# A change to a kernel

A Trainium2 kernel in raw Bass. Each change is traced through the code before it is run; then its result is given, and at the end why.

## The inputs

From the reference program:

~~~python
kernel_name = 'mk_decoder_preln_d1_seqx_r8_e6a80b'
~~~

The reference program's inputs, by name, type and shape:

~~~text
x: float32 [8, 128, 256]
ctx_2048: float32 [8, 128, 256]
L0_attn_wq_codes: float32 [256, 2048]
L0_attn_wq_scales: float32 [8, 2048]
L0_attn_bq: float32 [2048]
L0_attn_wk_codes: float32 [256, 2048]
L0_attn_wk_scales: float32 [8, 2048]
L0_attn_bk: float32 [2048]
L0_attn_wv_codes: float32 [256, 2048]
L0_attn_wv_scales: float32 [8, 2048]
L0_attn_bv: float32 [2048]
L0_attn_wo_codes: float32 [2048, 256]
L0_attn_wo_scales: float32 [64, 256]
L0_attn_bo: float32 [256]
L0_xattn_time_decay: float32 [256]
L0_xattn_time_first: float32 [256]
L0_ffn_W1: float32 [7, 256, 256]
L0_ffn_Wg: float32 [7, 256, 256]
L0_ffn_W2: float32 [7, 256, 256]
L0_ffn_Ws1: float32 [256, 256]
L0_ffn_Wsg: float32 [256, 256]
L0_ffn_Ws2: float32 [256, 256]
L0_ffn_gate_w: float32 [256, 7]
L0_ffn_gate_b: float32 [7]
L0_ffn_biases: float32 [7]
~~~

## The kernel

This version passes the check below. Parts that the changes do not touch are left out, as marked.

~~~python
from contextlib import ExitStack
import concourse.bass as bass
from concourse import mybir
F32 = mybir.dt.float32
F32R = mybir.dt.float32r
ALU = mybir.AluOpType
ACT = mybir.ActivationFunctionType
AX = mybir.AxisListType
P = 128
NB, S, D = 8, 128, 256
HALF = 4
T = HALF * S
NH, DH = 16, 128
KT = D // P
NE, TOPK = 7, 3
EXP = NE + 1
BLK = 32
STEPS = 2 * NH
UNITS = 2 * EXP
PW = KT * 3 * 2 * DH
OW = 2 * D
HW = KT * 2 * D
SEG = S + 1
EPS = 1e-5
EMPTY = -1e38
RESET = -2e38
SCALE = float(DH) ** -0.5
C_BQ, C_BK, C_BV, C_DECAY, C_FIRST, C_GATE = 0, NH, 2 * NH, 3 * NH, 3 * NH + KT, 3 * NH + 2 * KT
C_ALL = C_GATE + KT * NE
R_BO, R_GB, R_BIAS = 0, D, D + NE
R_ALL = D + 2 * NE
PASSES = ((0, 0), (0, 1), (1, 0))
def need(eng, sem, count):
    if not (isinstance(count, int) and count <= 0):
        eng.wait_ge(sem, count)
def live(i, n):
    return not isinstance(i, int) or 0 <= i < n
STAGES = {
# ... lines 39 to 44 left out
EARLY = ("stats_a", "norm_a", "keys_T", "k_copy")
ATTENTION_AT = {0: (36, 36), 1: (40, 44)}
EXPERTS_AT = {2: (8, 8), 3: (12, 14)}
GATE_PARTS = (2, 7, 6)
GATE_STEPS = sum(GATE_PARTS)
def beside(table, clock, stages, now):
    for pr, starts in table.items():
        for name, stage in stages.items():
            if STAGES[name][clock] + starts[name not in EARLY] == now:
                stage(pr)
def beside_attention(stages, m, s):
    beside(ATTENTION_AT, 0, stages, 2 * m + s)
def beside_experts(stages, u, s):
    beside(EXPERTS_AT, 1, stages, 4 * u + s)
def decoder_layer(nc, x_in, ctx_in, wqkv, sqkv, wo, so, wup, wdown, consts, rows, out):
    with ExitStack() as stack:
        def sb(name, shape, dt=F32):
            return stack.enter_context(nc.sbuf_tensor(name, shape, dt))
        def bank(name):
            return stack.enter_context(nc.psum_tensor(name, [P, 512], F32))
        def sem(name):
            return stack.enter_context(nc.semaphore(name))
        x = sb("x", [P, NB, D])
        ctxT = sb("ctxT", [P, KT, NB * S])
        cst = sb("cst", [P, C_ALL])
        row = sb("row", [P, R_ALL])
        ident = sb("ident", [P, P])
        xnT = [[sb(f"xnT{h}{s}", [P, KT, T], F32R) for s in "hl"] for h in range(2)]
        x3T = [[sb(f"x3T{h}{s}", [P, KT, T], F32R) for s in "hl"] for h in range(2)]
        w_st = [sb(f"w_st{i}", [P, PW]) for i in range(2)]
        s_st = [sb(f"s_st{i}", [P, PW]) for i in range(2)]
        wo_st = [sb(f"wo_st{i}", [P, OW]) for i in range(2)]
        so_st = [sb(f"so_st{i}", [P, OW]) for i in range(2)]
        w_s = [[sb(f"w_s{i}{s}", [P, PW], F32R) for s in "hl"] for i in range(2)]
        wo_s = [[sb(f"wo_s{i}{s}", [P, OW], F32R) for s in "hl"] for i in range(2)]
        q_s = [sb(f"q{s}", [P, T], F32R) for s in "hl"]
        k_s = [sb(f"k{s}", [P, T], F32R) for s in "hl"]
        v_sb = [sb(f"v{i}", [P, HALF, 2 * DH]) for i in range(2)]
        e_sb = sb("e_sb", [P, HALF, S])
        pn = sb("pn", [P, HALF, S])
        pT = sb("pT", [P, HALF, S])
        o_s = [sb(f"o{s}", [P, 4, T], F32R) for s in "hl"]
        mx, nmx, rsum, rinv = (sb(n, [P, HALF]) for n in ("mx", "nmx", "rsum", "rinv"))
        st, mv, veps, rstd, lnx = [], [], [], [], []
        for i in range(2):
            st.append(sb(f"st{i}", [P, 2, 6]))
# ... lines 91 to 111 left out
        hp = sb("hp", [P, 2, T])
        q_ps, k_ps, v_ps, s_ps, t_ps, o_ps, w_ps, aux = (
            bank(n) for n in ("q_ps", "k_ps", "v_ps", "s_ps", "t_ps", "o_ps", "w_ps", "aux"))
        h1_ps, hg_ps, y_ps = [q_ps, v_ps], [k_ps, s_ps], [o_ps, w_ps]
        x_in_s = [sem(f"x_in{i}") for i in range(3)]
        first_in, first_mul, first_hi, first_lo = (
            [sem(f"first_{n}{c}") for c in "qkv"] for n in ("in", "mul", "hi", "lo"))
        cst_in, row_in, ctx_in_s = sem("cst_in"), sem("row_in"), sem("ctx_in")
        w_in = [sem(f"w_in{i}") for i in range(2)]
        wo_in = [sem(f"wo_in{i}") for i in range(2)]
        stored = sem("stored")
        w_mul, w_hi, w_lo, wo_mul, wo_hi, wo_lo = (sem(n) for n in (
            "w_mul", "w_hi", "w_lo", "wo_mul", "wo_hi", "wo_lo"))
        q_psum, k_psum, v_psum, s_psum, t_psum, o_psum, wo_psum = (sem(n) for n in (
            "q_psum", "k_psum", "v_psum", "s_psum", "t_psum", "o_psum", "wo_psum"))
        q_hi, k_hi, q_lo, k_lo, v_cp, e_done, pt_cp, o_hi, o_lo = (sem(n) for n in (
            "q_hi", "k_hi", "q_lo", "k_lo", "v_cp", "e_done", "pt_cp", "o_hi", "o_lo"))
        s_max, n_max, r_inv, p_norm, wo_add = (sem(n) for n in (
            "s_max", "n_max", "r_inv", "p_norm", "wo_add"))
        ln_st, ln_mv, ln_ve, ln_rs, ln_x = ([sem(f"{n}_{a}") for a in "ab"] for n in (
            "ln_st", "ln_mv", "ln_ve", "ln_rs", "ln_x"))
        ln_T = sem("ln_T")
        xn_hi, xn_lo, x_bo = sem("xn_hi"), sem("xn_lo"), sem("x_bo")
        idn, consts_done, pads, wneg_s, dec_s = (sem(n) for n in (
            "idn", "consts_done", "pads", "wneg", "dec"))
        k_cp, uk_cp, p_scan, t_cp, q_max, d12_sub, d34_sub, e12_exp, e34_exp, v_mul, a_scan, b_scan = (sem(n) for n in (
            "k_cp", "uk_cp", "p_scan", "t_cp", "q_max", "d12_sub", "d34_sub", "e12_exp", "e34_exp", "v_mul", "a_scan", "b_scan"))
        n1_s, n2_s, d1_s, num_s, den_s, rec_s, y_s, y_psum, x2_s = (sem(n) for n in (
            "n1", "n2", "d1", "num_s", "den_s", "rec_s", "y_s", "y_psum", "x2_s"))
        x3_psum, x3_cp, x3_hi, x3_lo, lg_psum, lg_s = (sem(n) for n in (
            "x3_psum", "x3_cp", "x3_hi", "x3_lo", "lg_psum", "lg_s"))
        g_step, g_exp, g_done = sem("g_step"), sem("g_exp"), sem("g_done")
        h1_psum, hg_psum, sl_s, h_s, h_hi, y2_psum, acc = (sem(n) for n in (
            "h1_psum", "hg_psum", "sl_s", "h_s", "h_hi", "y2_psum", "acc"))
        h_lo = [sem(f"h_lo{mt}") for mt in range(2)]
        def qkv(i, s, kt, mat, a, b):
            at = (mat * KT + kt) * 2 * DH
            return w_s[i][s][:, at + a:at + b]
        def by_block(scales):
            rows_, n = scales.shape
            return scales.rearrange("b (o n) -> b o n", o=1).broadcast_to([rows_, BLK, n])
        def matrix(t, mat):
            return t[:, mat * PW // 3:(mat + 1) * PW // 3]
        def up(i, s, kt, mat, mt):
            at = (kt * 2 + mat) * D + mt * P
            return w_s[i][s][:, at:at + P]
        def seg(t, i=0):
            return t[:, i * 2 * KT:(i + 1) * 2 * KT, 1:SEG]
        def before(t, i=0):
            return t[:, i * 2 * KT:(i + 1) * 2 * KT, 0:S]
        def flat(t, i=0):
            return t[:, i * 2 * KT:(i + 1) * 2 * KT, :].rearrange("p s t -> p (s t)")
        def b_bank(pr):
            return aux if pr < 2 else t_ps
        block = stack.enter_context(nc.Block())
        @block.sync
        def _(sp):
            def load_w(p, i, g):
                need(sp, w_lo, p - 2)
                sp.dma_start(w_st[i][:], wqkv[g]).then_inc(w_in[i], 16)
                sp.dma_start(s_st[i][:], by_block(sqkv[g])).then_inc(w_in[i], 16)
            def load_wo(p, i, g):
                need(sp, wo_lo, p - 1)
                sp.dma_start(wo_st[i][:], wo[g]).then_inc(wo_in[i], 16)
                sp.dma_start(so_st[i][:], by_block(so[g])).then_inc(wo_in[i], 16)
            def load_up(u, i, e):
                need(sp, w_lo, NH + u - 2)
                sp.dma_start(w_st[i][:, 0:HW], wup[e]).then_inc(w_in[i], 16)
            def load_down(u, i, e):
                need(sp, wo_lo, NH + u - 1)
                sp.dma_start(wo_st[i][:], wdown[e]).then_inc(wo_in[i], 16)
            sp.dma_start(x[:, 0:2, :], x_in[:, 0:2, :]).then_inc(x_in_s[0], 16)
            for mat in range(3):
                sp.dma_start(matrix(w_st[0], mat), matrix(wqkv[0], mat)).then_inc(first_in[mat], 16)
                if mat:
                    sp.dma_start(matrix(s_st[0], mat), by_block(matrix(sqkv[0], mat))).then_inc(first_in[mat], 16)
            load_wo(0, 0, 0)
            load_w(1, 1, 1)
# ... lines 190 to 193 left out
                def two_pairs(t):
                    for k in range(2):
                        load_w(8 * h + 2 * t + 2 + k, k, 2 * t + 2 + k)
                        load_wo(8 * h + 2 * t + 1 + k, (1 + k) % 2, 2 * t + 1 + k)
# ... lines 198 to 210 left out
            for h in range(2):
# ... lines 212 to 215 left out
                if h == 0:
# ... lines 217 to 219 left out
                    load_down(8, 0, 0)
                else:
                    load_down(15, 1, 7)
            sp.wait_ge(acc, 2 * EXP)
            sp.dma_start(out[:, 0:HALF, :], x[:, 0:HALF, :]).then_inc(stored, 16)
            for bb in range(2):
                sp.wait_ge(acc, 4 * EXP - 1 + bb)
                b = HALF + 2 * bb
                sp.dma_start(out[:, b:b + 2, :], x[:, b:b + 2, :]).then_inc(stored, 16)
            sp.wait_ge(stored, 3 * 16)
        @block.gpsimd
        def _(pool):
            def mul_w(p, i, it):
                need(pool, w_in[i], 32 * (it + i))
                pool.tensor_tensor(w_st[i][:], w_st[i][:], s_st[i][:], ALU.mult).then_inc(w_mul, 1)
            def lo_w(p, i, n=PW):
                need(pool, w_hi, p)
                pool.tensor_tensor(w_s[i][1][:, 0:n], w_st[i][:, 0:n], w_s[i][0][:, 0:n].bitcast(F32),
                                   ALU.subtract).then_inc(w_lo, 1)
            def mul_wo(p, i, it):
                need(pool, wo_in[i], 32 * (it + 1))
                pool.tensor_tensor(wo_st[i][:], wo_st[i][:], so_st[i][:], ALU.mult).then_inc(wo_mul, 1)
            def lo_wo(p, i):
                need(pool, wo_hi, p + 1)
                pool.tensor_tensor(wo_s[i][1][:], wo_st[i][:], wo_s[i][0][:].bitcast(F32),
                                   ALU.subtract).then_inc(wo_lo, 1)
            def rstd_of(a, k):
                need(pool, ln_ve[a], k + 1)
                need(pool, ln_x[a], k)
                pool.tensor_tensor(rstd[a][:], veps[a][:], mhalf[:], ALU.pow).then_inc(ln_rs[a], 1)
            def add_bo(pr, b):
                need(pool, ln_x[0], pr + 1)
                if pr == 0:
                    pool.wait_ge(row_in, 16)
                bo = row[:, R_BO:R_BO + D].rearrange("p (o d) -> p o d", o=1).broadcast_to([P, 2, D])
                pool.tensor_tensor(x[:, b:b + 2, :], x[:, b:b + 2, :], bo, ALU.add).then_inc(x_bo, 1)
            def exponents(pr):
                need(pool, q_max, pr + 1)
                need(pool, t_cp, pr + 1)
                need(pool, e34_exp, pr)
                pool.tensor_tensor(seg(dd, 2), seg(dd, 2), seg(pp), ALU.subtract)
                pool.tensor_tensor(seg(dd, 3), seg(kp[pr % 2]), seg(pp), ALU.subtract).then_inc(d34_sub, 1)
            def value_products(pr):
                b = 2 * pr
                if pr == 0:
                    pool.wait_ge(ctx_in_s, 16)
                need(pool, e12_exp, pr + 1)
                need(pool, y_psum, pr)
                for ct in range(KT):
                    v = ctxT[:, ct, b * S:(b + 2) * S].rearrange("p (b t) -> p b t", b=2)
                    i = pool.tensor_tensor(num[:, 2 * ct:2 * ct + 2, :],
                                           ee[:, 2 * KT + 2 * ct:2 * KT + 2 * ct + 2, 1:SEG], v, ALU.mult)
                i.then_inc(n2_s, 1)
            def state_products(pr):
                need(pool, a_scan, pr + 1)
                pool.tensor_tensor(uk[pr][:], seg(ee, 0), before(ap), ALU.mult).then_inc(n1_s, 1)
                need(pool, b_scan, pr + 1)
                need(pool, rec_s, 2 * pr)
                pool.tensor_tensor(den[:], seg(ee, 0), before(bp), ALU.mult).then_inc(d1_s, 1)
            def lo_x3(pr):
                h, c = pr // 2, 2 * S * (pr % 2)
                need(pool, x3_hi, pr + 1)
                pool.tensor_tensor(x3T[h][1][:, :, c:c + 2 * S], x3f[:],
                                   x3T[h][0][:, :, c:c + 2 * S].bitcast(F32),
                                   ALU.subtract).then_inc(x3_lo, 1)
# ... lines 285 to 293 left out
            rstd_of(0, 1)
            pool.wait_ge(first_in[2], 32)
            v0 = matrix(w_st[0], 2)
            pool.tensor_tensor(v0, v0, matrix(s_st[0], 2), ALU.mult).then_inc(first_mul[2], 1)
            pool.wait_ge(first_hi[2], 1)
            pool.tensor_tensor(matrix(w_s[0][1], 2), v0, matrix(w_s[0][0], 2).bitcast(F32),
                               ALU.subtract).then_inc(first_lo[2], 1)
            mul_wo(0, 0, 0)
            mul_w(1, 1, 0)
            def wo_splits(p, k, it):
                lo_wo(p - 1, k)
                if live(p, NH):
                    mul_wo(p, (1 + k) % 2, it + k)
            def turn(it, sides=None):
                for k in range(2):
                    p = 2 * it + 1 + k
                    lo_w(p, (1 + k) % 2, HW if isinstance(p, int) and p == NH else PW)
                    wo_first = not (isinstance(p, int) and p == 1)
                    if wo_first:
                        wo_splits(p, k, it)
                    if sides:
                        sides(4 * it + 2 * k, 0)
                        sides(4 * it + 2 * k, 1)
                    if live(p + 1, NH):
                        mul_w(p + 1, k % 2, it + 1)
                    if not wo_first:
                        wo_splits(p, k, it)
                    if sides:
                        sides(4 * it + 2 * k + 1, 0)
                        sides(4 * it + 2 * k + 1, 1)
            def first_norms(m, s):
                if (m, s) == (1, 0):
                    rstd_of(0, 2)
                elif (m, s) == (2, 1):
                    rstd_of(0, 3)
                elif s == 1 and m % 2:
                    add_bo(m // 2, 2 * (m // 2))
            def half_1_bias(m, s):
                if m in (NH, NH + 1) and s == 1:
                    add_bo(2 + m - NH, HALF + 2 * (m - NH))
            stages = {
                "stats_a": lambda pr: rstd_of(0, 4 + pr), "exponents": exponents, "value_products": value_products,
                "state_products": state_products,
                "add_y": lambda pr: rstd_of(1, pr), "x3_split": lo_x3,
            }
            turn(0, first_norms)
            with pool.Fori(1, 4) as it:
                turn(it)
            for t in range(4, 8):
                turn(t, lambda m, s: (half_1_bias(m, s), beside_attention(stages, m, s)))
            def lo_h(u, k):
                need(pool, h_hi, 2 * u + 2)
                pool.tensor_tensor(o_s[1][:, 2 * k + 1, :], hp[:, 1, :], o_s[0][:, 2 * k + 1, :].bitcast(F32),
                                   ALU.subtract).then_inc(h_lo[1], 1)
            def unit(u, k, sides=None):
                if live(u - 1, UNITS):
                    lo_h(u - 1, 1 - k)
                if live(u + 1, UNITS):
                    lo_w(NH + u + 1, (k + 1) % 2, HW)
                if sides:
                    sides(u, 0)
                lo_wo(NH + u, k)
                if sides:
                    for s in range(1, 4):
                        sides(u, s)
            for u in range(EXP + 2):
                unit(u, u % 2, lambda u, s: beside_experts(stages, u, s))
            with pool.Fori(5, 7) as t:
                for k in range(2):
                    unit(2 * t + k, k)
            unit(14, 0)
# ... lines 365 to 367 left out
        def _(act):
            def ln1_hi(pr, h, hp_):
                need(act, ln_T, pr + 1)
                act.copy(xnT[h][0][:, :, 2 * S * hp_:2 * S * (hp_ + 1)],
                         aux[:].rearrange("p (k t) -> p k t", k=KT)).then_inc(xn_hi, 1)
            def softmax_exp(n):
                need(act, n_max, n + 1)
                need(act, p_norm, n)
                for b in range(HALF):
                    i = act.activation(e_sb[:, b, :], s_ps[:, b * S:(b + 1) * S], ACT.Exp, bias=nmx[:, b:b + 1],
                                       scale=SCALE, accum_out=rsum[:, b:b + 1])
                i.then_inc(e_done, 1)
            def hi_of(n, ps, dst, bias, ready, done, used):
                need(act, ready, n + 1)
                need(act, used, n)
                act.activation(dst, ps[:], ACT.Identity, bias=bias).then_inc(done, 1)
            def hi_w(p, i, n=PW):
                act.copy(w_s[i][0][:, 0:n], w_st[i][:, 0:n]).then_inc(w_hi, 1)
            def hi_wo(p, i):
                act.copy(wo_s[i][0][:], wo_st[i][:]).then_inc(wo_hi, 1)
            def k_copy(pr):
                need(act, ln_T, 4 + pr + 1)
                need(act, d34_sub, pr - 1)
                act.copy(seg(kp[pr % 2]), aux[:].rearrange("p (s t) -> p s t", t=S)).then_inc(k_cp, 1)
            def uk_add(pr):
                act.wait_ge(k_cp, pr + 1)
                if pr < 3:
                    need(act, num_s, pr)
                for ct in range(KT):
                    i = act.activation(uk[pr][:, 2 * ct:2 * ct + 2, :], kp[pr % 2][:, 2 * ct:2 * ct + 2, 1:SEG],
                                       ACT.Identity, bias=cst[:, C_FIRST + ct:C_FIRST + ct + 1])
                i.then_inc(uk_cp, 1)
            def decayed(pr):
                need(act, p_scan, pr + 1)
                if pr == 0:
                    act.wait_ge(dec_s, 1)
                need(act, e34_exp, pr)
                for ct in range(KT):
                    at = 4 * KT + 2 * ct
                    i = act.activation(dd[:, at:at + 2, 1:SEG], pp[:, 2 * ct:2 * ct + 2, 0:S],
                                       ACT.Identity, bias=wneg[:, ct:ct + 1])
                i.then_inc(t_cp, 1)
            def exp_12(pr):
                need(act, d12_sub, pr + 1)
                need(act, den_s, pr)
                act.activation(ee[:, 0:4 * KT, 1:SEG], dd[:, 0:4 * KT, 1:SEG], ACT.Exp).then_inc(e12_exp, 1)
            def exp_34(pr):
                need(act, d34_sub, pr + 1)
                need(act, b_scan, pr)
                act.activation(ee[:, 4 * KT:, 1:SEG], dd[:, 4 * KT:, 1:SEG], ACT.Exp).then_inc(e34_exp, 1)
            def x3_copies(pr):
                h, c = pr // 2, 2 * S * (pr % 2)
                need(act, x3_psum, pr + 1)
                need(act, x3_lo, pr)
                act.copy(x3f[:], b_bank(pr)[:].rearrange("p (k t) -> p k t", k=KT)).then_inc(x3_cp, 1)
                act.wait_ge(x3_cp, pr + 1)
                act.copy(x3T[h][0][:, :, c:c + 2 * S], x3f[:]).then_inc(x3_hi, 1)
            act.dma_start(matrix(s_st[0], 0), by_block(matrix(sqkv[0], 0))).then_inc(first_in[0], 16)
            act.dma_start(x[:, 2:HALF, :], x_in[:, 2:HALF, :]).then_inc(x_in_s[1], 16)
            act.dma_start(cst[:], consts).then_inc(cst_in, 16)
            act.dma_start(row[:], rows.broadcast_to([P, R_ALL])).then_inc(row_in, 16)
            for mat in range(3):
                act.wait_ge(first_mul[mat], 1)
                act.copy(matrix(w_s[0][0], mat), matrix(w_st[0], mat)).then_inc(first_hi[mat], 1)
                if mat < 2:
                    ln1_hi(mat, 0, mat)
            act.wait_ge(cst_in, 16)
            act.activation(wneg[:], cst[:, C_DECAY:C_DECAY + KT], ACT.Exp).then_inc(wneg_s, 1)
            def step(it, j, half, sides=None):
                m = 4 * it + j
                head = lambda i: i % NH if isinstance(i, int) else i - NH * half
                if live(m - 1, STEPS):
                    softmax_exp(m - 1)
                if live(m - 2, STEPS):
                    n = m - 2
                    hi_of(n, o_ps, o_s[0][:, (j - 2) % 4, :], cst[:, bass.ds(C_BV + head(n), 1)],
                          o_psum, o_hi, o_lo)
                if live(m, STEPS):
                    hi_of(m, q_ps, q_s[0][:], cst[:, bass.ds(C_BQ + head(m), 1)], q_psum, q_hi, q_lo)
                    hi_of(m, k_ps, k_s[0][:], cst[:, bass.ds(C_BK + head(m), 1)], k_psum, k_hi, k_lo)
                    need(act, v_psum, m + 1)
                    b = 2 * (j % 2)
                    act.copy(v_sb[j // 2 % 2][:, b:b + 2, :],
                             v_ps[:].rearrange("p (b f) -> p b f", b=2)).then_inc(v_cp, 1)
                if sides:
                    sides(0)
                if live(m - 1, STEPS):
                    need(act, t_psum, m)
                    act.copy(pT[:], t_ps[:].rearrange("p (b f) -> p b f", b=HALF)).then_inc(pt_cp, 1)
                if live(m, STEPS):
                    if j % 2:
                        p = 2 * it + (j + 3) // 2
                        if live(p, NH):
                            need(act, w_mul, p)
                            hi_w(p, (j + 3) // 2 % 2)
# ... lines 463 to 470 left out
                if sides:
                    sides(1)
            def turn(it, half, sides=None):
                for j in range(4):
                    step(it, j, half, (lambda s: sides(j, s)) if sides else None)
            def first_norms(j, s):
                if s == 0 and j >= 2:
                    ln1_hi(j, 1, j - 2)
# ... lines 479 to 483 left out
            def loaded(t, i):
                return 32 * (NH // 2 - 1 + i) + 16 * (t + 1)
            def gate_exp(h):
                act.wait_ge(g_step, GATE_STEPS * h + GATE_PARTS[0])
                act.activation(gp[:], g1[:], ACT.Exp).then_inc(g_exp, 1)
            def silu(r, mt):
                need(act, h1_psum, r + 1)
                need(act, h_s, r - 1)
                act.activation(sl[:, mt, :], h1_ps[mt][:], ACT.Silu).then_inc(sl_s, 1)
            for m in range(NH, STEPS + 2):
                if m == STEPS - 2:
# ... lines 495 to 498 left out
                if m == STEPS:
# ... lines 500 to 503 left out
                    for mt in range(2):
                        silu(mt, mt)
            def unit(t, k, sides=None):
                u, n = 2 * t + k, (k + 1) % 2
                if live(u + 1, UNITS) and not (isinstance(u, int) and u == 0):
# ... lines 509 to 518 left out
                for mt in range(2):
# ... lines 520 to 524 left out
                    need(act, h_s, r + 1)
                    act.copy(o_s[0][:, 2 * k + mt, :], hp[:, mt, :]).then_inc(h_hi, 1)
                    if sides:
                        sides(2 + mt)
            def gate_or_beside(u, s):
                if (u, s) == (EXP + 1, 1):
                    gate_exp(1)
                beside_experts(stages, u, s)
# ... lines 533 to 540 left out
        def _(dve):
            sub, mult, add = ALU.subtract, ALU.mult, ALU.add
            def stats(a, k, b):
# ... lines 544 to 553 left out
                need(dve, ln_rs[a], k)
                dve.tensor_scalar(veps[a][:], mv[a][:, :, 1], EPS, None, add).then_inc(ln_ve[a], 1)
            def normalised(a, k, b):
                need(dve, ln_rs[a], k + 1)
                need(dve, x3_psum if a else ln_T, k)
                for i in range(2):
                    s = dve.tensor_scalar(lnx[a][:, i, :], x[:, b + i, :], mv[a][:, i, 0:1],
                                          rstd[a][:, i:i + 1], sub, mult)
                s.then_inc(ln_x[a], 1)
            def ln1_lo(pr, h, hp_):
                need(dve, xn_hi, pr + 1)
                c = slice(2 * S * hp_, 2 * S * (hp_ + 1))
                dve.tensor_tensor(xnT[h][1][:, :, c], aux[:].rearrange("p (k t) -> p k t", k=KT),
                                  xnT[h][0][:, :, c].bitcast(F32), sub).then_inc(xn_lo, 1)
            def add_out(w, j, half):
                need(dve, wo_psum, w + 1)
                if isinstance(w, int):
                    half = w // NH
                    if NH <= w < NH + 2:
                        dve.wait_ge(x_bo, w - NH + 3)
                need(dve, wo_add, w)
                b = HALF * half + 2 * (j % 2)
                xb = x[:, b:b + 2, :]
                dve.tensor_tensor(xb, w_ps[:].rearrange("p (b d) -> p b d", b=2), xb, add).then_inc(wo_add, 1)
            def softmax_max(n):
                need(dve, s_psum, n + 1)
                need(dve, n_max, n)
                dve.tensor_reduce(mx[:], s_ps[:].rearrange("p (b k) -> p b k", b=HALF), AX.X,
                                  ALU.max).then_inc(s_max, 1)
                dve.wait_ge(s_max, n + 1)
                need(dve, e_done, n)
                dve.tensor_scalar(nmx[:], mx[:], -SCALE, None, mult).then_inc(n_max, 1)
            def softmax_norm(n):
                need(dve, e_done, n + 1)
                need(dve, p_norm, n)
                dve.reciprocal(rinv[:], rsum[:]).then_inc(r_inv, 1)
                dve.wait_ge(r_inv, n + 1)
                need(dve, t_psum, n)
                ri = rinv[:].rearrange("p (b o) -> p b o", o=1).broadcast_to([P, HALF, S])
                dve.tensor_tensor(pn[:], e_sb[:], ri, mult).then_inc(p_norm, 1)
            def gated(u, mt):
                r = 2 * u + mt
                need(dve, sl_s, r + 1)
                need(dve, hg_psum, r + 1)
                need(dve, h_lo[mt], u)
                dve.tensor_tensor(hp[:, mt, :], sl[:, mt, :], hg_ps[mt][:], mult).then_inc(h_s, 1)
            def lo_of(n, ps, hi, lo, bias, ready, done):
                need(dve, ready, n + 1)
                dve.scalar_tensor_tensor(lo, ps[:], bias, hi.bitcast(F32), add, sub).then_inc(done, 1)
            def maxima(pr):
                need(dve, uk_cp, pr + 1)
                if pr == 0:
                    dve.wait_ge(pads, 1)
                dve.tensor_tensor_scan(flat(pp), flat(decay), flat(kp[pr % 2]), 0.0, add, ALU.max).then_inc(p_scan, 1)
                dve.wait_ge(p_scan, pr + 1)
                need(dve, n1_s, pr)
                dve.tensor_tensor(seg(ap), before(pp), uk[pr][:], ALU.max).then_inc(q_max, 1)
                dve.wait_ge(q_max, pr + 1)
                need(dve, e12_exp, pr)
                dve.tensor_tensor(seg(dd, 0), before(pp), seg(ap), sub)
                dve.tensor_tensor(seg(dd, 1), uk[pr][:], seg(ap), sub).then_inc(d12_sub, 1)
            def scans(pr):
                if pr == 0:
                    dve.wait_ge(ctx_in_s, 16)
                need(dve, e34_exp, pr + 1)
                for ct in range(KT):
                    v = ctxT[:, ct, 2 * pr * S:2 * (pr + 1) * S].rearrange("p (b t) -> p b t", b=2)
                    i = dve.tensor_tensor(vp[:, 2 * ct:2 * ct + 2, 1:SEG],
                                          ee[:, 6 * KT + 2 * ct:6 * KT + 2 * ct + 2, 1:SEG], v, mult)
                i.then_inc(v_mul, 1)
                need(dve, v_mul, pr + 1)
                dve.tensor_tensor_scan(flat(ap), flat(ee, 2), flat(vp), 0.0, mult, add).then_inc(a_scan, 1)
                dve.tensor_tensor_scan(flat(bp), flat(ee, 2), flat(ee, 3), 0.0, mult, add).then_inc(b_scan, 1)
            def sums(pr):
                need(dve, n1_s, pr + 1)
                need(dve, n2_s, pr + 1)
                dve.tensor_tensor(num[:], num[:], uk[pr][:], add).then_inc(num_s, 1)
                need(dve, d1_s, pr + 1)
                dve.tensor_tensor(den[:], den[:], seg(ee, 1), add).then_inc(den_s, 1)
            def inverse_1(pr):
                dve.wait_ge(den_s, pr + 1)
                dve.reciprocal(tq[:, 0:2, :], den[:, 0:2, :]).then_inc(rec_s, 1)
            def inverse_2(pr):
                dve.reciprocal(tq[:, 2:4, :], den[:, 2:4, :]).then_inc(rec_s, 1)
                dve.wait_ge(rec_s, 2 * pr + 2)
                dve.tensor_tensor(num[:], num[:], tq[:], mult).then_inc(y_s, 1)
            def add_y(pr):
                b = 2 * pr
                need(dve, y_psum, pr + 1)
                for i in range(2):
                    s = dve.tensor_tensor(x[:, b + i, :], b_bank(pr)[:, D * i:D * (i + 1)], x[:, b + i, :], add)
                s.then_inc(x2_s, 1)
                dve.wait_ge(x2_s, pr + 1)
                stats(1, pr, b)
            def logits(pr):
                b = 2 * pr
                need(dve, lg_psum, pr + 1)
                for i in range(2):
                    s = dve.tensor_tensor(lg[:, b + i, :], b_bank(pr)[:, NE * i:NE * (i + 1)], row[:, R_GB:R_GB + NE],
                                          add)
                s.then_inc(lg_s, 1)
            def first_mul_of(mat):
                dve.wait_ge(first_in[mat], 32)
                w0 = matrix(w_st[0], mat)
                dve.tensor_tensor(w0, w0, matrix(s_st[0], mat), mult).then_inc(first_mul[mat], 1)
            def first_lo_of(mat):
                dve.wait_ge(first_hi[mat], 1)
                dve.tensor_tensor(matrix(w_s[0][1], mat), matrix(w_st[0], mat),
                                  matrix(w_s[0][0], mat).bitcast(F32), sub).then_inc(first_lo[mat], 1)
            dve.wait_ge(x_in_s[0], 16)
            stats(0, 0, 0)
            first_mul_of(0)
            normalised(0, 0, 0)
            dve.wait_ge(x_in_s[1], 16)
            stats(0, 1, 2)
            first_lo_of(0)
            first_mul_of(1)
            normalised(0, 1, 2)
            ln1_lo(0, 0, 0)
            first_lo_of(1)
            ln1_lo(1, 0, 1)
            def recurrence_constants():
                for t, v in ((kp[0], EMPTY), (kp[1], EMPTY), (vp, 0.0), (ee, 0.0)):
                    dve.memset(t[:, :, 0], v).then_inc(consts_done, 1)
                dve.memset(we[:], 1.0).then_inc(consts_done, 1)
                dve.memset(decay[:], 0.0).then_inc(consts_done, 1)
                dve.wait_ge(wneg_s, 1)
                dve.tensor_scalar(wneg[:], wneg[:], -1.0, None, mult).then_inc(dec_s, 1)
                dve.wait_ge(dec_s, 1)
                dve.wait_ge(consts_done, 6)
                for ct in range(KT):
                    c = decay[:, 2 * ct:2 * ct + 2, 1:SEG]
                    dve.tensor_scalar(c, c, wneg[:, ct:ct + 1], None, add)
                dve.memset(decay[:, :, 0], RESET).then_inc(pads, 1)
            def step(it, j, half, sides=None):
                m = 4 * it + j
                head = lambda i: i % NH if isinstance(i, int) else i - NH * half
                if live(m - 1, STEPS):
                    softmax_max(m - 1)
                if live(m - 4, STEPS):
                    add_out(m - 4, j, half)
                if live(m - 1, STEPS):
                    softmax_norm(m - 1)
                if isinstance(m, int) and m == STEPS + 1:
                    for mt in range(2):
                        gated(0, mt)
                if sides:
                    sides(m, 0)
                if live(m - 2, STEPS):
                    n, i = m - 2, (j - 2) % 4
                    lo_of(n, o_ps, o_s[0][:, i, :], o_s[1][:, i, :], cst[:, bass.ds(C_BV + head(n), 1)],
                          o_hi, o_lo)
                if live(m, STEPS):
                    lo_of(m, q_ps, q_s[0][:], q_s[1][:], cst[:, bass.ds(C_BQ + head(m), 1)], q_hi, q_lo)
                    lo_of(m, k_ps, k_s[0][:], k_s[1][:], cst[:, bass.ds(C_BK + head(m), 1)], k_hi, k_lo)
                if sides:
                    sides(m, 1)
            def first_norms(j, s):
                if (j, s) == (0, 1):
                    dve.wait_ge(x_in_s[2], 16)
                    stats(0, 2, HALF)
                elif s == 0 and j >= 2:
                    normalised(0, j, HALF + 2 * (j - 2))
                elif s == 1 and j >= 2:
                    if j == 2:
                        stats(0, 3, HALF + 2)
                    ln1_lo(j, 1, j - 2)
            def stats_a(pr):
                dve.wait_ge(wo_add, NH * (pr // 2 + 1) - 1 + pr % 2)
                stats(0, 4 + pr, 2 * pr)
# ... lines 724 to 738 left out
                def then(i):
                    count[0] += 1
                    i.then_inc(g_step, 1)
                    dve.wait_ge(g_step, count[0])
# ... lines 743 to 767 left out
            def lo_h(u, k=0):
                need(dve, h_hi, 2 * u + 1)
                dve.tensor_tensor(o_s[1][:, 2 * k, :], hp[:, 0, :], o_s[0][:, 2 * k, :].bitcast(F32),
                                  sub).then_inc(h_lo[0], 1)
            for m in range(NH, STEPS + 4):
                step(m // 4, m % 4, 1, lambda m, s: beside_attention(stages, m, s))
# ... lines 774 to 779 left out
            def add_expert(u, half):
                for bb in range(2):
                    need(dve, y2_psum, 2 * u + bb + 1)
                    need(dve, acc, 2 * u + bb - 1)
                    for i in range(2):
                        b = HALF * half + 2 * bb + i
                        e = u - EXP * half
                        s = dve.scalar_tensor_tensor(x[:, b, :], y_ps[bb][:, D * i:D * (i + 1)],
                                                     we[:, b, bass.ds(e, 1)], x[:, b, :], mult, add)
                    s.then_inc(acc, 1)
            def unit(t, k, half, sides=None):
                u = 2 * t + k
                if not (isinstance(u, int) and u < 2):
# ... lines 793 to 804 left out
            def gate_or_beside(u, s):
                beside_experts(stages, u, s)
                if (u, s) == (EXP + 1, 0):
                    gate(1, 0)
                elif u % EXP == 1 and s >= 2:
                    gate(u // EXP, s - 1)
# ... lines 811 to 821 left out
        def _(pe):
            def split_mm(out_, pairs):
                every = [(l[a], r[b]) for l, r in pairs for a, b in PASSES]
                for i, (l, r) in enumerate(every):
                    mm = pe.matmul(out_, l, r, start=i == 0, stop=i == len(every) - 1)
                return mm
            def ln_transpose(a, k, bank_):
                need(pe, ln_x[a], k + 1)
                for kt in range(KT):
                    for b in range(2):
                        at = (2 * kt + b) * S
                        mm = pe.transpose(bank_[:, at:at + S], lnx[a][:, b, kt * P:(kt + 1) * P], ident[:])
                return mm
            def ln1_T(pr):
                need(pe, xn_lo, pr)
                ln_transpose(0, pr, aux).then_inc(ln_T, 1)
            def scores(n):
                need(pe, q_lo, n + 1)
                need(pe, k_lo, n + 1)
                need(pe, e_done, n)
                for b in range(HALF):
                    c = slice(b * S, (b + 1) * S)
                    mm = split_mm(s_ps[:, c], [([t[:, c] for t in q_s], [t[:, c] for t in k_s])])
                mm.then_inc(s_psum, 1)
            def attend(n, j, vcount):
                need(pe, pt_cp, n + 1)
                need(pe, v_cp, vcount)
                need(pe, o_lo, n)
                i, f = j // 2, (j % 2) * DH
                for b in range(HALF):
                    mm = pe.matmul(o_ps[:, b * S:(b + 1) * S], v_sb[i][:, b, f:f + DH], pT[:, b, :],
                                   start=True, stop=True)
                mm.then_inc(o_psum, 1)
            def project(m, j, half, pair):
                i, f = j // 2, (j % 2) * DH
                xs = xnT[half]
                if not (isinstance(pair, int) and pair == 0):
                    need(pe, w_lo, pair)
                need(pe, xn_lo, 2 * (half + 1))
                for mat, ps, ready, used in ((0, q_ps, q_psum, q_lo), (1, k_ps, k_psum, k_lo)):
                    if isinstance(m, int) and m == 0:
                        pe.wait_ge(first_lo[mat], 1)
                    need(pe, used, m)
                    split_mm(ps[:], [([qkv(i, s, kt, mat, f, f + DH) for s in range(2)],
                                      [xs[s][:, kt, :] for s in range(2)]) for kt in range(KT)]).then_inc(ready, 1)
                need(pe, v_cp, m)
                if isinstance(m, int) and m == 0:
                    pe.wait_ge(first_lo[2], 1)
                for b in range(2):
                    t = (2 * (j % 2) + b) * S
                    mm = split_mm(v_ps[:, 2 * DH * b:2 * DH * (b + 1)],
                                  [([xs[s][:, kt, t:t + S] for s in range(2)],
                                    [qkv(i, s, kt, 2, 0, 2 * DH) for s in range(2)]) for kt in range(KT)])
                mm.then_inc(v_psum, 1)
            def prob_T(n):
                need(pe, p_norm, n + 1)
                need(pe, pt_cp, n)
                for b in range(HALF):
                    mm = pe.transpose(t_ps[:, b * S:(b + 1) * S], pn[:, b, :], ident[:])
                mm.then_inc(t_psum, 1)
            def project_out(w, j, pair):
                need(pe, o_lo, 2 * pair + 2)
                need(pe, wo_lo, pair + 1)
                need(pe, wo_add, w)
                i = j // 2
                for b in range(2):
                    t = (2 * (j % 2) + b) * S
                    mm = split_mm(w_ps[:, D * b:D * (b + 1)],
                                  [([o_s[s][:, 2 * i + h, t:t + S] for s in range(2)],
                                    [wo_s[i][s][:, D * h:D * (h + 1)] for s in range(2)]) for h in range(2)])
                mm.then_inc(wo_psum, 1)
            def step(it, j, half, sides=None):
                m = 4 * it + j
                if live(m - 1, STEPS):
# ... lines 896 to 908 left out
            def first_norms(j, s):
                if s == 0 and j >= 2:
                    ln1_T(j)
            def keys_T(pr):
                need(pe, xn_lo, 4)
                need(pe, k_cp, pr)
                if pr == 2:
                    pe.wait_ge(lg_s, 2)
                ln_transpose(0, 4 + pr, aux).then_inc(ln_T, 1)
            def outputs_T(pr):
# ... lines 919 to 922 left out
                elif pr == 2:
                    pe.wait_ge(pt_cp, STEPS)
                else:
                    pe.wait_ge(lg_s, pr)
                for b in range(2):
                    for ct in range(KT):
                        at = D * b + P * ct
                        mm = pe.transpose(bank_[:, at:at + P], num[:, 2 * ct + b, :], ident[:])
                mm.then_inc(y_psum, 1)
            def x3_T(pr):
                need(pe, x2_s, pr + 1)
                ln_transpose(1, pr, b_bank(pr)).then_inc(x3_psum, 1)
            def gate_logits(pr):
                need(pe, x3_cp, pr + 1)
                if pr == 0:
                    pe.wait_ge(cst_in, 16)
                for b in range(2):
                    for kt in range(KT):
                        at = C_GATE + NE * kt
                        mm = pe.matmul(b_bank(pr)[:, NE * b:NE * (b + 1)], x3f[:, kt, b * S:(b + 1) * S],
                                       cst[:, at:at + NE], start=kt == 0, stop=kt == KT - 1)
                mm.then_inc(lg_psum, 1)
            stages = {"keys_T": keys_T, "outputs_T": outputs_T, "x3_T": x3_T, "gate_logits": gate_logits}
            pe.wait_ge(idn, 5)
# ... lines 947 to 949 left out
                step(0, j, 0, first_norms)
            with pe.Fori(1, 4) as it:
                for j in range(4):
                    step(it, j, 0)
            def up_projection(u, k, half, mt):
                need(pe, w_lo, NH + u)
                need(pe, x3_lo, 2 * (half + 1))
                xs = x3T[half]
                if isinstance(u, int) and u == 0:
                    for used in ((q_lo, k_lo), (v_cp, e_done))[mt]:
                        pe.wait_ge(used, STEPS)
                for mat, ps, ready, used in ((0, h1_ps, h1_psum, sl_s), (1, hg_ps, hg_psum, h_s)):
                    need(pe, used, 2 * u + mt - 1)
                    split_mm(ps[mt][:], [([up(k, s, kt, mat, mt) for s in range(2)],
                                          [xs[s][:, kt, :] for s in range(2)])
                                         for kt in range(KT)]).then_inc(ready, 1)
            def down_projection(u, k, bb):
                for lo in h_lo:
                    need(pe, lo, u + 1)
                need(pe, wo_lo, NH + u + 1)
                if isinstance(u, int) and u == 0:
                    pe.wait_ge((o_lo, wo_add)[bb], STEPS)
                need(pe, acc, 2 * u + bb - 1)
                for i in range(2):
                    t = (2 * bb + i) * S
                    mm = split_mm(y_ps[bb][:, D * i:D * (i + 1)],
                                  [([o_s[s][:, 2 * k + kt, t:t + S] for s in range(2)],
                                    [wo_s[k][s][:, D * kt:D * (kt + 1)] for s in range(2)])
                                   for kt in range(KT)])
                mm.then_inc(y2_psum, 1)
            def end_or_beside(m, s):
                if STEPS <= m < STEPS + 2:
                    up_projection(m - STEPS, m - STEPS, 0, s)
                else:
                    beside_attention(stages, m, s)
# ... lines 985 to 1006 left out
def kernel(**inputs):
# ... lines 1008 to 1013 left out
    def by_pair(mats, rows, tiles):
        t = np.stack(mats).reshape(len(mats), tiles, rows, pairs, 2 * DH)
        return np.ascontiguousarray(t.transpose(3, 2, 0, 1, 4)).reshape(pairs, rows, -1)
    def over_block(s):
        return s
# ... lines 1019 to 1039 left out
    t = {k: nc.dram_tensor(k, v.shape, mb.dt.from_np(v.dtype), kind="ExternalInput").ap()
         for k, v in arrays.items()}
    out = nc.dram_tensor("out", (S, NB, D), mb.dt.from_np(arrays["x_in"].dtype), kind="ExternalOutput").ap()
# ... lines 1043 to 1047 left out
~~~

## The check

Each version is built for the chip and then run in the instruction-level simulator with its race detector on. The run must end, and the outputs must be finite and agree with the reference within bounds. A version can fail by a data race, a semaphore race, a deadlock, NaN or inf, wrong values, a read of memory that it has not written, or a refusal by the build. The simulator fills memory that was never written with NaN and refuses most reads of bytes that still belong to an earlier tile.

## Change 1, to the kernel above

~~~diff
--- before.py
+++ after.py
@@ -77,8 +77,7 @@
         so_st = [sb(f"so_st{i}", [P, OW]) for i in range(2)]
         w_s = [[sb(f"w_s{i}{s}", [P, PW], F32R) for s in "hl"] for i in range(2)]
         wo_s = [[sb(f"wo_s{i}{s}", [P, OW], F32R) for s in "hl"] for i in range(2)]
-        q_s = [sb(f"q{s}", [P, T], F32R) for s in "hl"]
-        k_s = [sb(f"k{s}", [P, T], F32R) for s in "hl"]
+        q_sb, k_sb = sb("q_sb", [P, T]), sb("k_sb", [P, T])
         v_sb = [sb(f"v{i}", [P, HALF, 2 * DH]) for i in range(2)]
         e_sb = sb("e_sb", [P, HALF, S])
         pn = sb("pn", [P, HALF, S])
@@ -124,8 +123,8 @@
             "w_mul", "w_hi", "w_lo", "wo_mul", "wo_hi", "wo_lo"))
         q_psum, k_psum, v_psum, s_psum, t_psum, o_psum, wo_psum = (sem(n) for n in (
             "q_psum", "k_psum", "v_psum", "s_psum", "t_psum", "o_psum", "wo_psum"))
-        q_hi, k_hi, q_lo, k_lo, v_cp, e_done, pt_cp, o_hi, o_lo = (sem(n) for n in (
-            "q_hi", "k_hi", "q_lo", "k_lo", "v_cp", "e_done", "pt_cp", "o_hi", "o_lo"))
+        q_done, k_done, v_cp, e_done, pt_cp, o_hi, o_lo = (sem(n) for n in (
+            "q_done", "k_done", "v_cp", "e_done", "pt_cp", "o_hi", "o_lo"))
         s_max, n_max, r_inv, p_norm, wo_add = (sem(n) for n in (
             "s_max", "n_max", "r_inv", "p_norm", "wo_add"))
         ln_st, ln_mv, ln_ve, ln_rs, ln_x = ([sem(f"{n}_{a}") for a in "ab"] for n in (
@@ -232,15 +231,15 @@
             def mul_w(p, i, it):
                 need(pool, w_in[i], 32 * (it + i))
                 pool.tensor_tensor(w_st[i][:], w_st[i][:], s_st[i][:], ALU.mult).then_inc(w_mul, 1)
-            def lo_w(p, i, n=PW):
-                need(pool, w_hi, p)
-                pool.tensor_tensor(w_s[i][1][:, 0:n], w_st[i][:, 0:n], w_s[i][0][:, 0:n].bitcast(F32),
+            def lo_up(u, i):
+                need(pool, w_hi, NH + u)
+                pool.tensor_tensor(w_s[i][1][:, 0:HW], w_st[i][:, 0:HW], w_s[i][0][:, 0:HW].bitcast(F32),
                                    ALU.subtract).then_inc(w_lo, 1)
             def mul_wo(p, i, it):
                 need(pool, wo_in[i], 32 * (it + 1))
                 pool.tensor_tensor(wo_st[i][:], wo_st[i][:], so_st[i][:], ALU.mult).then_inc(wo_mul, 1)
-            def lo_wo(p, i):
-                need(pool, wo_hi, p + 1)
+            def lo_down(u, i):
+                need(pool, wo_hi, NH + u + 1)
                 pool.tensor_tensor(wo_s[i][1][:], wo_st[i][:], wo_s[i][0][:].bitcast(F32),
                                    ALU.subtract).then_inc(wo_lo, 1)
             def rstd_of(a, k):
@@ -300,24 +299,16 @@
                                ALU.subtract).then_inc(first_lo[2], 1)
             mul_wo(0, 0, 0)
             mul_w(1, 1, 0)
-            def wo_splits(p, k, it):
-                lo_wo(p - 1, k)
-                if live(p, NH):
-                    mul_wo(p, (1 + k) % 2, it + k)
             def turn(it, sides=None):
                 for k in range(2):
                     p = 2 * it + 1 + k
-                    lo_w(p, (1 + k) % 2, HW if isinstance(p, int) and p == NH else PW)
-                    wo_first = not (isinstance(p, int) and p == 1)
-                    if wo_first:
-                        wo_splits(p, k, it)
+                    if live(p + 1, NH):
+                        mul_w(p + 1, k % 2, it + 1)
                     if sides:
                         sides(4 * it + 2 * k, 0)
                         sides(4 * it + 2 * k, 1)
-                    if live(p + 1, NH):
-                        mul_w(p + 1, k % 2, it + 1)
-                    if not wo_first:
-                        wo_splits(p, k, it)
+                    if live(p, NH):
+                        mul_wo(p, (1 + k) % 2, it + k)
                     if sides:
                         sides(4 * it + 2 * k + 1, 0)
                         sides(4 * it + 2 * k + 1, 1)
@@ -341,6 +332,9 @@
                 turn(it)
             for t in range(4, 8):
                 turn(t, lambda m, s: (half_1_bias(m, s), beside_attention(stages, m, s)))
+            pool.wait_ge(w_lo, NH - 1)
+            lo_up(0, 0)
+            pool.wait_ge(wo_lo, NH)
             def lo_h(u, k):
                 need(pool, h_hi, 2 * u + 2)
                 pool.tensor_tensor(o_s[1][:, 2 * k + 1, :], hp[:, 1, :], o_s[0][:, 2 * k + 1, :].bitcast(F32),
@@ -349,10 +343,10 @@
                 if live(u - 1, UNITS):
                     lo_h(u - 1, 1 - k)
                 if live(u + 1, UNITS):
-                    lo_w(NH + u + 1, (k + 1) % 2, HW)
+                    lo_up(u + 1, (k + 1) % 2)
                 if sides:
                     sides(u, 0)
-                lo_wo(NH + u, k)
+                lo_down(u, k)
                 if sides:
                     for s in range(1, 4):
                         sides(u, s)
@@ -377,7 +371,7 @@
                     i = act.activation(e_sb[:, b, :], s_ps[:, b * S:(b + 1) * S], ACT.Exp, bias=nmx[:, b:b + 1],
                                        scale=SCALE, accum_out=rsum[:, b:b + 1])
                 i.then_inc(e_done, 1)
-            def hi_of(n, ps, dst, bias, ready, done, used):
+            def biased(n, ps, dst, bias, ready, done, used):
                 need(act, ready, n + 1)
                 need(act, used, n)
                 act.activation(dst, ps[:], ACT.Identity, bias=bias).then_inc(done, 1)
@@ -440,11 +434,10 @@
                     softmax_exp(m - 1)
                 if live(m - 2, STEPS):
                     n = m - 2
-                    hi_of(n, o_ps, o_s[0][:, (j - 2) % 4, :], cst[:, bass.ds(C_BV + head(n), 1)],
+                    biased(n, o_ps, o_s[0][:, (j - 2) % 4, :], cst[:, bass.ds(C_BV + head(n), 1)],
                           o_psum, o_hi, o_lo)
                 if live(m, STEPS):
-                    hi_of(m, q_ps, q_s[0][:], cst[:, bass.ds(C_BQ + head(m), 1)], q_psum, q_hi, q_lo)
-                    hi_of(m, k_ps, k_s[0][:], cst[:, bass.ds(C_BK + head(m), 1)], k_psum, k_hi, k_lo)
+                    biased(m, q_ps, q_sb[:], cst[:, bass.ds(C_BQ + head(m), 1)], q_psum, q_done, s_psum)
                     need(act, v_psum, m + 1)
                     b = 2 * (j % 2)
                     act.copy(v_sb[j // 2 % 2][:, b:b + 2, :],
@@ -565,6 +558,13 @@
                 c = slice(2 * S * hp_, 2 * S * (hp_ + 1))
                 dve.tensor_tensor(xnT[h][1][:, :, c], aux[:].rearrange("p (k t) -> p k t", k=KT),
                                   xnT[h][0][:, :, c].bitcast(F32), sub).then_inc(xn_lo, 1)
+            def lo_w(p, i):
+                if live(p, NH):
+                    need(dve, w_hi, p)
+                    dve.tensor_tensor(w_s[i][1][:], w_st[i][:], w_s[i][0][:].bitcast(F32), sub).then_inc(w_lo, 1)
+            def lo_wo(p, i):
+                need(dve, wo_hi, p + 1)
+                dve.tensor_tensor(wo_s[i][1][:], wo_st[i][:], wo_s[i][0][:].bitcast(F32), sub).then_inc(wo_lo, 1)
             def add_out(w, j, half):
                 need(dve, wo_psum, w + 1)
                 if isinstance(w, int):
@@ -672,6 +672,7 @@
             ln1_lo(0, 0, 0)
             first_lo_of(1)
             ln1_lo(1, 0, 1)
+            dve.wait_ge(cst_in, 16)
             def recurrence_constants():
                 for t, v in ((kp[0], EMPTY), (kp[1], EMPTY), (vp, 0.0), (ee, 0.0)):
                     dve.memset(t[:, :, 0], v).then_inc(consts_done, 1)
@@ -704,8 +705,16 @@
                     lo_of(n, o_ps, o_s[0][:, i, :], o_s[1][:, i, :], cst[:, bass.ds(C_BV + head(n), 1)],
                           o_hi, o_lo)
                 if live(m, STEPS):
-                    lo_of(m, q_ps, q_s[0][:], q_s[1][:], cst[:, bass.ds(C_BQ + head(m), 1)], q_hi, q_lo)
-                    lo_of(m, k_ps, k_s[0][:], k_s[1][:], cst[:, bass.ds(C_BK + head(m), 1)], k_hi, k_lo)
+                    need(dve, k_psum, m + 1)
+                    dve.tensor_scalar(k_sb[:], k_ps[:], cst[:, bass.ds(C_BK + head(m), 1)], None,
+                                      add).then_inc(k_done, 1)
+                    if isinstance(m, int) and m < 2:
+                        if m == 1:
+                            lo_w(1, 1)
+                    elif j % 2 == 0:
+                        lo_w(2 * it + 1 + j // 2, (1 + j // 2) % 2)
+                    if j % 2:
+                        lo_wo(2 * it + j // 2, j // 2)
                 if sides:
                     sides(m, 1)
             def first_norms(j, s):
@@ -836,12 +845,12 @@
                 need(pe, xn_lo, pr)
                 ln_transpose(0, pr, aux).then_inc(ln_T, 1)
             def scores(n):
-                need(pe, q_lo, n + 1)
-                need(pe, k_lo, n + 1)
+                need(pe, q_done, n + 1)
+                need(pe, k_done, n + 1)
                 need(pe, e_done, n)
                 for b in range(HALF):
                     c = slice(b * S, (b + 1) * S)
-                    mm = split_mm(s_ps[:, c], [([t[:, c] for t in q_s], [t[:, c] for t in k_s])])
+                    mm = pe.matmul(s_ps[:, c], q_sb[:, c], k_sb[:, c], start=True, stop=True)
                 mm.then_inc(s_psum, 1)
             def attend(n, j, vcount):
                 need(pe, pt_cp, n + 1)
@@ -858,7 +867,7 @@
                 if not (isinstance(pair, int) and pair == 0):
                     need(pe, w_lo, pair)
                 need(pe, xn_lo, 2 * (half + 1))
-                for mat, ps, ready, used in ((0, q_ps, q_psum, q_lo), (1, k_ps, k_psum, k_lo)):
+                for mat, ps, ready, used in ((0, q_ps, q_psum, q_done), (1, k_ps, k_psum, k_done)):
                     if isinstance(m, int) and m == 0:
                         pe.wait_ge(first_lo[mat], 1)
                     need(pe, used, m)
@@ -956,7 +965,7 @@
                 need(pe, x3_lo, 2 * (half + 1))
                 xs = x3T[half]
                 if isinstance(u, int) and u == 0:
-                    for used in ((q_lo, k_lo), (v_cp, e_done))[mt]:
+                    for used in ((q_done, k_done), (v_cp, e_done))[mt]:
                         pe.wait_ge(used, STEPS)
                 for mat, ps, ready, used in ((0, h1_ps, h1_psum, sl_s), (1, hg_ps, hg_psum, h_s)):
                     need(pe, used, 2 * u + mt - 1)
~~~

### Trace

1. Hunks in order.
 - Buffers: `q_s`, `k_s` (two F32R tiles each) become `q_sb`, `k_sb`, F32 `[P, T]`.
 - Semaphores: `q_hi, k_hi, q_lo, k_lo` become `q_done, k_done`.
 - Pool: `lo_w`, `lo_wo` become `lo_up`, `lo_down`; `turn` keeps `mul_w`, the sides and `mul_wo`, reordered; after turn 7 come `wait_ge(w_lo, NH - 1)`, `lo_up(0, 0)`, `wait_ge(wo_lo, NH)`; `unit` uses the new names.
 - ACT: `hi_of` is renamed `biased`; q is written once, with `used` = `s_psum`; the k write is gone.
 - DVE: gains `lo_w`, `lo_wo`, a `cst_in` wait and the k bias add from `k_ps`.
 - PE: `scores` is one F32 matmul per block; `project` and `up_projection` wait on the new names.

2. New operands. `pe.matmul(s_ps[:, c], q_sb[:, c], k_sb[:, c], start=True, stop=True)` has two F32 SBUF operands, 128 columns, and 512 bytes of one bank. `attend` already multiplies F32 `v_sb` by `pT`. Each block starts and ends its own group, so clearing the bank's written bits at the next block loses no partial sum. The k add reads one PSUM tensor and a `[P, 1]` F32 scalar and writes F32 SBUF, all from partition 0. SBUF use falls by 4 KiB per partition.

3. Does k's bias exist when DVE reads it? `cst` is loaded by an ACT DMA with `cst_in` +16, and `dve.wait_ge(cst_in, 16)` precedes every step. It exists.

4. Can DVE overwrite `k_sb` while `scores(m-1)` reads it? At step m DVE begins with `softmax_max(m - 1)`, whose `need(dve, s_psum, n + 1)` is s_psum >= m. At m=1 that is 1, at m=17 it is 17, at m=31 it is 31. `s_psum` is attached to the last score matmul, and the Trainium skill states that matmuls complete in program order. The whole of `scores(m-1)` is therefore done before the write. ACT's q write waits on `s_psum` >= m directly. Both WAR hazards are ordered.

5. Bank reuse. Previously both ACT and DVE read `q_ps` and `k_ps`; now ACT alone reads `q_ps` and DVE alone reads `k_ps`. `project(m)` waits `q_done` >= m and `k_done` >= m, each attached to that reader of step m-1. `up_projection` for u=0, mt=0 waits both at 32, and both receive exactly 32 increments. No two engines meet in these banks.

6. Which pairs does DVE split? m=0 gives none; m=1 gives `lo_w(1, 1)` and `lo_wo(0, 0)`; m=2 gives `lo_w(2, 0)`; m=3 gives `lo_wo(1, 1)`; m=4 gives `lo_w(3, 1)`. In the loop form it=2, j=2 gives p=6, slot 0. m=28 gives p=15, slot 1; m=30 gives p=16, which `live(p, NH)` drops; m=31 gives `lo_wo(15, 1)`. So `w_lo` reaches 15 and `wo_lo` 16 from DVE.

7. Semaphore mixing: can Pool's increments meet a wait meant for DVE's? Pool waits `w_lo` >= 15, all of DVE's increments, before `lo_up(0)` makes it 16. It waits `wo_lo` >= 16 before `lo_down(0)` makes it 17. `lo_up(u)` needs w_hi 16+u and `lo_down(u)` needs wo_hi 17+u, the old values at p=16+u. The two incrementers are strictly sequenced on each semaphore.

8. Staging reuse, since Pool order no longer places `lo_w` before `mul_w`. `mul_w(2, 0, 1)` waits w_in[0] 32 and `mul_w(3, 1, 1)` waits w_in[1] 64. The refill `load_w(3)` waits w_lo 1, so DVE's read of pair 1 in `w_st[1]` has ended. Generally load p waits w_lo p-2. `mul_wo(2, 0, 1)` waits wo_in[0] 64, and `load_wo(2)` waits wo_lo 1, after `lo_wo(0)`. The first refill of slot 0 is gated in lines 190 to 193, which are left out and unchanged.

9. Split-weight overwrite. Could `lo_w(p)` write `w_s[i][1]` while PE reads pair p-2? It waits w_hi p. ACT issues `hi_w(p)` at step 2p-3, after `need(act, v_psum, m + 1)` = 2p-2, which covers the last projection of pair p-2. For p=2 that is v_psum 2, projections 0 and 1. ACT's write of `w_s[i][0]` follows w_mul p, hence load p, hence w_lo p-2, so DVE's read has finished. For `lo_wo(q)` at step 2q+1, DVE has just run `add_out(2q-3)`, waiting wo_psum >= 2q-2, which covers pair q-2's output projection. The removed Pool order is replaced by explicit waits.

10. Deadlock over w: DVE at m=2p-2 waits w_hi p from ACT step 2p-3. That needs w_mul p, hence load p, hence `lo_w(p-2)` at DVE step 2p-6. SP's preceding `load_wo(p-2)` needs `lo_wo(p-4)` at step 2p-7. PE first needs w_lo p at m=2p, two steps later. At m=1 `lo_w(1, 1)` waits w_hi 1: the passing Pool issued the corresponding subtract before `mul_w(2)`, and printed ACT code waits w_mul 2 in step 1, so `hi_w(1)` comes no later than that point. These chains run backwards in time only.

11. Deadlock over wo: the ACT calls of `hi_wo` lie in left-out lines (463 to 470). The passing code bounds them for later pairs. Its Pool ran `lo_wo(q)` before `mul_w(q+2)`, and ACT waits for that multiply at step 2q+1; so `hi_wo(q)` is issued before that point for q >= 1, in time for DVE's `lo_wo(q)` at step 2q+1. If ACT does it at step 2q, it needs `mul_wo(q)`, which now follows the Pool sides of 2q-2, themselves earlier. For q=0 the old order was reversed (`wo_first` false), so that bound does not apply; if the regular pattern holds, `hi_wo(0)` falls at step 0. The printed code shows no cycle here, but the placement for q=0 is unseen.

12. Pool startup: sides(0) are empty, `mul_wo(1)` needs no DVE split, then `rstd_of(0, 2)` follows DVE's `stats(0, 2, HALF)` of step 0. `mul_w(3)` then needs w_lo 1 from DVE step 1, which does not need that rstd until `normalised` at step 2. `rstd_of(0, 3)` follows and serves step 3. No circular wait forms.

13. End of attention: Pool runs the sides through m=31, then waits w_lo 15 (DVE step 28). `lo_up(0)` waits w_hi 16, whose ACT call is left out but was required by the old `lo_w(16)`. PE's `up_projection(0)` starts at m=32, behind its own sides of m<=31, so sides that Pool now finishes first do not wait on it as printed. wo_lo 16 comes from DVE step 31.

14. Values: full F32 scores replace three split products with the same operand order and biases, so no term is lost. The riskiest new access is DVE's write of `k_sb`, closed by `need(dve, s_psum, n + 1)` in `softmax_max`. The remaining doubt is the unseen `hi_wo(0)` placement, which could only turn into a hang. The forecast is a pass.

Verdict before the run: it passes the check (chance of passing: 84 in 100).

### Result

The version passed the check.

## Why change 1 passed

A near version failed with a data race:

~~~text
RaceCondition: Single-core race (core 0)
READ(cst) without proper synchronization with prior op WRITE(cst) that updates cst_in to 16, but this READ only waited on cst_in >= 0. The prior op is SDMA packets on HWDGE queue of Activation (qActDynamicHW) engines 0,1,2,3,4,5,6,7,8,9,10,11,12,13,14,15 (#2 on engine 0).
Prior Instruction I-628 : ACT DMACopy out=[dt.float32@cst_set:[[66, 128], [1, 66]]] in=[dt.float32@consts_set:[[66, 128], [1, 66]]] queue=qActDynamicHW mode=Copy oob_is_err=True cce_op=AluOpType.bypass single_packet=False ant_dge_precooked=True  update:S[cst_in]+=16
[cut]
~~~

From that version to this one:

~~~diff
--- before.py
+++ after.py
@@ -673,4 +673,5 @@
             first_lo_of(1)
             ln1_lo(1, 0, 1)
+            dve.wait_ge(cst_in, 16)
             def recurrence_constants():
                 for t, v in ((kp[0], EMPTY), (kp[1], EMPTY), (vp, 0.0), (ee, 0.0)):
@@ -708,7 +709,10 @@
                     dve.tensor_scalar(k_sb[:], k_ps[:], cst[:, bass.ds(C_BK + head(m), 1)], None,
                                       add).then_inc(k_done, 1)
-                    if j % 2 == 0:
+                    if isinstance(m, int) and m < 2:
+                        if m == 1:
+                            lo_w(1, 1)
+                    elif j % 2 == 0:
                         lo_w(2 * it + 1 + j // 2, (1 + j // 2) % 2)
-                    else:
+                    if j % 2:
                         lo_wo(2 * it + j // 2, j // 2)
                 if sides:
~~~

The change could most easily have broken at DVE's bias read for k. The new `dve.tensor_scalar(k_sb[:], k_ps[:], cst[...])` waits only on `k_psum`, which PE increments. At step 0 the printed PE code of `project` waits neither on `cst_in` nor on anything that ACT raises after its own wait for it, so that chain says nothing about the DMA that fills `cst`.

In the kernel before the change, DVE also read `cst` there, in `lo_of`. That read waited on `q_hi` or `k_hi`, which ACT raised after its own `act.wait_ge(cst_in, 16)`. Removing DVE's `q_hi` wait along with the k copy on ACT and `k_hi` removed that transitive order. The added `dve.wait_ge(cst_in, 16)`, placed before DVE's steps, restores it directly.

The near version lacked that line, and its message says so: the read of `cst` "only waited on cst_in >= 0", against the ACT DMA that updates `cst_in` by 16. The reading instruction is cut off; it is likely the k bias add of step 0. The near version also placed `lo_w` differently in the first two steps; the message does not touch that, and its effect alone is not run.

The deciding rule is the message's: a read must be ordered after the write's completion, here after the DMA's update of `cst_in` to 16. The DMA page likewise says that only the full 16 means all data has landed.

The `k_sb` overwrite is held by `need(dve, s_psum, n + 1)`. The pass settles nothing about the chip.

The trace in hindsight. The forecast was right. Step 3 decided it, naming `dve.wait_ge(cst_in, 16)`, though without saying that the lost `q_hi` and `k_hi` chains made it necessary; step 14 ranked the `k_sb` write riskier.

Step 11 is false in "is issued before that point for q >= 1". The bound rests on `mul_w(q+2)`, which `live(p + 1, NH)` drops for pairs 16 and 17, so it holds for q from 1 to 13. For q = 14 and 15 the `hi_wo` calls lie in left-out lines.

Step 10 is false for p = 3 in "`lo_w(p-2)` at DVE step 2p-6": `lo_w(1, 1)` runs at step 1, not step 0, as step 6 has it. That chain still runs backwards in time, since DVE waits for w_hi 3 only at step 4.

Steps 8, 10, 11 and 13 rest partly on left-out lines, and step 11 guesses that `hi_wo(0)` falls at step 0. The pass settles, for the simulator, that `hi_wo(0)` causes no hang.

To carry over. When a read is switched from one engine's semaphore to another's, list every buffer that the read uses, constants included, and check that each one's DMA wait is still reached, directly or through the new chain.
